# A change to a kernel

A Trainium2 kernel in raw Bass. Each change is traced through the code before it is run; then its result is given, and at the end why.

## The inputs

From the reference program:

~~~python
kernel_name = 'mk_seq_postln_d2_jaxref_r8_9ad444'
~~~

The reference program's inputs, by name, type and shape:

~~~text
L0_attn_hidden_states: float32 [1, 1024, 512]
L0_attn_w_in: float32 [1284, 512]
L0_attn_conv_w: float32 [768, 4]
L0_attn_conv_b: float32 [768]
L0_attn_A_log: float32 [4]
L0_attn_D: float32 [4]
L0_attn_dt_bias: float32 [4]
L0_attn_w_out: float32 [512, 512]
L0_attn_ln1_w: float32 [512]
L0_attn_ln2_w: float32 [512]
L0_attn_gate_w: float32 [1792, 512]
L0_attn_up_w: float32 [1792, 512]
L0_attn_down_w: float32 [512, 1792]
L0_ffn_W_gate: float32 [1376, 512]
L0_ffn_W_up: float32 [1376, 512]
L0_ffn_W_down: float32 [512, 1376]
L1_attn_weight_qkv: float32 [6144, 512]
L1_attn_weight_proj: float32 [512, 4096]
L1_ffn_gate_w: float32 [512, 8]
L1_ffn_up_w: float32 [512, 1024]
L1_ffn_down_w: float32 [1024, 512]
L1_ffn_fc1_w: float32 [512, 256]
L1_ffn_fc2_w: float32 [256, 512]
L1_ffn_expert_w: float32 [256, 256]
L1_ffn_ln_gamma: float32 [512]
L1_ffn_ln_beta: float32 [512]
~~~

## The kernel

This version passes the check below. Parts that the changes do not touch are left out, as marked.

~~~python
import concourse.bass as bass
from concourse import mybir
P = 128
T = 1024
D = 512
NT = T // P
KD = D // P
HALF = 512
NH = 4
NCONV = 6
TAPS = 4
MIX_BANKS = (3, 4, 5, 7)
# ... lines 13 to 26 left out
    def __init__(self, layer, first, tiles, final, attention=False):
        self.layer, self.first, self.tiles, self.final = layer, first, tiles, final
# ... lines 29 to 33 left out
        self.opening = self.gated and first == 0
# ... lines 35 to 54 left out
        self.at = tile - block.first
        self.slot = tile % 2
def plan():
# ... lines 58 to 64 left out
        b.group0, b.down0, b.norm0, b.rstd0, b.split0 = groups, downs, norms, scales, splits
# ... lines 66 to 80 left out
    ssd = Block("SSD", 0, 0, True)
    ssd.norm0 = 0
    for i, b in enumerate(blocks):
        b.group1 = b.group0 + 2 * b.straight
        before = blocks[i - 1] if i else ssd
# ... lines 86 to 101 left out
    for other in "MFE":
# ... lines 103 to 112 left out
def heir(layer, tile):
# ... lines 114 to 117 left out
    other = "F" if layer == "M" else "E"
    return other, tile % 2 if (tile + 2 - TILES[layer]) % 2 != tile % 2 else tile + 2 - TILES[layer]
def sevens(layer, tile):
    return layer in "MF" and tile >= 4
def seven_use(layer, tile):
    slot = tile % 2
    return tile // 2 - 2 if layer == "M" else 5 + tile // 2 - 2
def build_program(nc, t):
    blocks, units = plan()
    here = [16512]
    def place(name, shape, dtype=F32, at=None):
        size = 4
        for n in shape:
            size *= n
        if at is None:
            at = here[0]
            here[0] = at + (size + 31) // 32 * 32
        return nc.alloc_sbuf_tensor_at(name, [P, *shape], dtype, offset=at), at + (size + 31) // 32 * 32
    xres, _ = place("xres", [NT, D])
    xT_hi_at = here[0]
    xT_hi, _ = place("xT_hi", [KD, T], F32R)
    xT_lo_at = here[0]
    xT_lo, _ = place("xT_lo", [KD, T], F32R)
    mix_at = here[0]
    mix, _ = place("mix", [KD, D])
    a_lo, _ = place("a_lo", [KD, D], F32R, at=here[0] - KD * D * 4)
    here[0] += KD * D * 4
    xl_hi, e = place("xl_hi", [2, T], F32R, at=here[0] - 2 * KD * D * 4)
    xl_lo, e = place("xl_lo", [2, T], F32R, at=e)
# ... lines 147 to 151 left out
    raw.append(place("raw3", [2 * KD * P])[0])
# ... lines 153 to 156 left out
    a_hi, _ = place("a_hi", [KD, D], F32R, at=xn_at)
    assert here[0] == xn_at + KD * D * 4
    ln2, _ = place("ln2", [D])
    gamma, _ = place("gamma", [D])
    ln1, _ = place("ln1", [KD])
    beta, _ = place("beta", [D])
    ident, _ = place("ident", [P])
    tri, _ = place("tri", [P])
    after, _ = place("after", [P], F32R)
    below, _ = place("below", [P], F32R)
    ident_r, _ = place("ident_r", [P], F32R)
    ones, _ = place("ones", [P], F32R)
    conv_w, _ = place("conv_w", [NCONV, TAPS])
    conv_b, _ = place("conv_b", [NCONV])
    heads_in, _ = place("heads_in", [3, NH])
    dtw, _ = place("dtw", [KD, NH])
    dtw_hl, _ = place("dtw_hl", [KD, 2 * NH], F32R)
    gw, _ = place("gw", [KD, 8])
    gw_hl, _ = place("gw_hl", [KD, 16], F32R)
    fold = {n: place(f"fold{n}", [n])[0] for n in (NH, 8)}
    neg_A, _ = place("neg_A", [NH])
    dts = [place(f"dts{i}", [NT, NH])[0] for i in range(6)]
    dt_sp, _ = place("dt_sp", [NT, NH])
    decay, _ = place("decay", [NT, NH])
    decay_hl, _ = place("decay_hl", [NT, 2, NH], F32R)
    to_end, _ = place("to_end", [NT, NH])
    ends, _ = place("ends", [2, NT, NH])
    stat, _ = place("stat", [NT, 6])
    mv, _ = place("mv", [NT, 2])
    ve, _ = place("ve", [NT])
    ry, _ = place("ry", [NT])
    rt, _ = place("rt", [NT])
    shift, _ = place("shift", [BATCH])
    top8, _ = place("top8", [NT, 8])
    route, _ = place("route", [NT])
    spare, _ = place("spare", [3])
    act_spare, _ = place("act_spare", [1])
    region = here[0]
    xBC, e = place("xBC", [NCONV, T + TAPS - 1], at=region)
    z, e_z = place("z", [NH, T], at=e)
    acc = [None, None]
    acc[0], e = place("acc0", [T], at=e_z)
    acc[1], e = place("acc1", [T], at=e)
# ... lines 200 to 203 left out
    r_row, e = place("r_row", [2, HALF], at=e)
    e_mix = e
    x_f, _ = place("x_f", [KD, T], at=xT_lo_at)
    wv_hi, _ = place("wv_hi", [NKV, D], F32R, at=mix_at)
    wv_lo, _ = place("wv_lo", [NKV, D], F32R, at=wv_at)
    wps_lo, _ = place("wps_lo", [NKV, D], F32R, at=wps_at)
    wps_hi = []
    for i in range(NKV):
        if i < SPARE_WPS:
            w, e_mix = place(f"wps_hi{i}", [D], F32R, at=e_mix)
        else:
            w, _ = place(f"wps_hi{i}", [D], F32R, at=xT_hi_at + (i - SPARE_WPS) * D * 4)
        wps_hi.append(w)
    atri, e = place("atri", [2 * NH, P], F32R, at=e_z)
    Xdt, e = place("Xdt", [2, NH, P], at=e)
    assert e <= e_z + 2 * T * 4
    wo_hi, e = place("wo_hi", [KD, D], F32R, at=e_z + 2 * T * 4)
# ... lines 221 to 232 left out
    MAXT = max(b.tiles for b in blocks if b.gated)
    hT, _ = place("hT", [MAXT, T], at=region)
    h_lo, e = place("h_lo", [MAXT, T], F32R, at=region)
# ... lines 236 to 250 stand in the diff
        up_odd[i], e = place(f"up_odd{i}", [HALF], at=e)
    sg = up_odd
    ux_at = e
# ... lines 254 to 260 left out
    hE, _ = place("hE", [8, T], at=region)
    hE_lo, e = place("hE_lo", [8, T], F32R, at=region)
    hE_hi, e = place("hE_hi", [4, T], F32R, at=e)
# ... lines 264 to 268 left out
    for i in range(2):
        sgE[i], e = place(f"sgE{i}", [HALF], at=e)
    e2_lo, e = place("e2_lo", [2, D], F32R, at=e)
    end = max(end, e)
    e2_hi, _ = place("e2_hi", [2, D], F32R, at=raw3_at)
    ex, _ = place("ex", [2, 2 * P + D], at=wdE_lo_at + 4 * D * 4)
    ex_lo, _ = place("ex_lo", [2, 2 * P + D], F32R, at=wdE_lo_at + 4 * D * 4)
    ex_hi, _ = place("ex_hi", [2, 2 * P + D], F32R, at=wdE_hi_at + 4 * D * 4)
    assert end <= nc.sbuf_usable_end, end
    bank = [nc.alloc_psum_tensor(f"bank{i}", [P, 512], F32) for i in range(8)]
# ... lines 279 to 291 stand in the diff
        gate_mm up_mm act_done h_done split_hi split_lo down_mm r_done
        mixhl_hi mixhl_lo gateT_mm gateT_done logits_mm route_done route_mm routed_done rstd_done beta_done r2_done ht_done x_added out_done out_sent0 out_sent1""".split()
    S = {n: nc.alloc_semaphore(n) for n in names}
    def wait(e, name, value):
        if isinstance(value, int) and value <= 0:
            return
        e.wait_ge(S[name], value)
    def tok(i):
        return bass.ds(i * P, P)
# ... lines 301 to 304 left out
    def halves(x, k, odd):
        return x[:, 2 * k:2 * k + 2, :].rearrange("p k (q e n) -> p k e q n", q=NT // 2, e=2)[:, :, odd]
    def quarters(x):
        return x.rearrange("p k (q n) -> p k q n", q=NT // 2)
    def of_bank(i):
        return bank[i][:, :].rearrange("p (q n) -> p q n", q=NT // 2)
    def of_h(u, odd):
        return hT[:, u.at, :].rearrange("p (q e n) -> p e q n", q=NT // 2, e=2)[:, odd]
    def top_of(b, first, stop):
        if not b.moe:
            return h_hi[:, first:stop, :]
        return xT_hi[:, :, :] if first else hE_hi[:, :, :]
# ... lines 317 to 319 left out
    with block:
        @block.sync
        def _(sp):
# ... lines 323 to 333 left out
            def load_xT(half, pair):
                at, cols = slice(2 * pair, 2 * pair + 2), slice(half * HALF, (half + 1) * HALF)
# ... lines 336 to 399 left out
        def _(pool):
# ... lines 401 to 412 left out
            for cols in (NH, 8):
                pool.tensor_tensor(fold[cols][0:2 * cols, :], ident[0:2 * cols, 0:cols], ident[0:2 * cols, cols:2 * cols],
                                   ALU.add).then_inc(S["consts"], 1)
            def lo(slot, use, src, hi, dst):
                pool.wait_ge(S[f"w_hi{slot}"], use + 1)
                pool.tensor_tensor(dst, src, hi.bitcast(F32), ALU.subtract).then_inc(S[f"w_lo{slot}"], 1)
# ... lines 419 to 429 left out
            def step(ins):
                steps[0] += 1
                ins.then_inc(S["pool_sum"], 1)
                pool.wait_ge(S["pool_sum"], steps[0])
            def sums(layer, tile):
# ... lines 435 to 440 left out
                pool.tensor_tensor(w[:, 2, :], w[:, 0, :], w[:, 2, :], ALU.subtract).then_inc(S[f"sums{s}"], 1)
# ... lines 442 to 475 left out
            def add_x(c):
                pool.wait_ge(S["ht_done"], c + 1)
                for i in range(2):
                    at = slice(i * 2 * P, (i + 1) * 2 * P)
                    ins = pool.tensor_tensor(xres[:, c, at], xres[:, c, at], rb[c % 2][:, at], ALU.add)
# ... lines 481 to 484 left out
            for s in range(2):
                lo_up("M", s)
# ... lines 487 to 502 left out
            def split_lo(b, i):
# ... lines 504 to 507 left out
                pool.tensor_tensor(dst[:, first:stop, at], src[:, first:stop, at],
                                   top_of(b, first, stop)[:, :, at].bitcast(F32), ALU.subtract).then_inc(S["split_lo"], 1)
# ... lines 510 to 516 left out
            def mix_rest():
                pool.wait_ge(S["mixhl_hi"], 1)
                for k in range(KD):
                    ins = pool.tensor_tensor(a_lo[:, k, :], mix[:, k, :], a_hi[:, k, :].bitcast(F32), ALU.subtract)
                ins.then_inc(S["mixhl_lo"], 1)
            for b in blocks:
# ... lines 523 to 534 left out
                if b.moe:
                    pool.wait_ge(S["ex_hi"], 1)
                    for k in range(2):
                        ins = pool.tensor_tensor(ex_lo[:, k, :], ex[:, k, :], ex_hi[:, k, :].bitcast(F32), ALU.subtract)
# ... lines 539 to 549 left out
                for p in range(b.straight // 2 if b.gated else 0):
                    if p == 0 and b.pending is not None and b.pending.layer == "SSD":
# ... lines 552 to 557 left out
                    for s in range(2):
                        following = heir(b.layer, b.first + 2 * p + s)
                        if following is not None and not sevens(*following):
                            rest_of(*following)
                if b.seven:
# ... lines 563 to 565 left out
                    if b.final:
                        rest_of(*own)
                        if b.layer == "F":
# ... lines 569 to 574 left out
                elif not b.attention:
                    for i in range(2, 4) if b.opening else ():
                        split_lo(b, i)
                    if b.opening:
# ... lines 579 to 582 left out
        def _(act):
            def copy(dst, src, name):
                return act.activation(dst, src, ACT.Copy).then_inc(S[name], 1)
            def hi(slot, use, src, dst):
                wait(act, f"raw_in{slot}", 16 * (use + 1))
                copy(dst, src, f"w_hi{slot}")
# ... lines 589 to 598 left out
            def hi_sums(layer, tile):
                if sevens(layer, tile):
                    s = tile % 2
                    wait(act, f"sums{s}", 2 * seven_use(layer, tile) + 2)
                    copy(ux_hi[s][:, :, :, :].rearrange("p a k n -> p a (k n)"), rx[s][:, :, :], f"ux_hi{s}")
            def hi_down(b, p):
                n = b.pairs[p]
                hi(2, down_use(blocks, b, p), raw[2][:, 0:n * D].rearrange("p (k n) -> p k n", k=n),
                   (wdE_hi if b.moe else wd_hi)[:, 2 * p:2 * p + n, :])
# ... lines 608 to 613 stand in the diff
                wait(act, f"xT_in{2 * half + k // 2}", 16)
                at = slice(half * HALF, (half + 1) * HALF)
                act.activation(xT_hi[:, k, at], x_f[:, k, at], ACT.Copy, scale=ln1[:, k:k + 1]).then_inc(S["x1_hi"], 1)
            def diagonal(half):
# ... lines 618 to 622 left out
            def row(half):
                act.wait_ge(S["r1_mm"], half + 1)
                copy(r_row[:, half, :], bank[4 + half][:, :], "r1_row")
# ... lines 626 to 638 left out
            def z_silu(g):
                piece, half, f = P1[g]
                act.wait_ge(S["p1_done"], g + 1)
                zt = z[:, 2 * piece + f - NCONV, half * HALF:(half + 1) * HALF]
                act.activation(zt, zt, ACT.Silu)
            def top_wv():
                act.wait_ge(S["wv_in"], 16)
                for i in range(0, NKV, 2):
                    copy(wv_hi[:, i:i + 2, :], wv[:, i:i + 2, :], "wv_hi")
            def top_wps(start, stop):
                for i in range(start, stop):
                    act.wait_ge(S[f"wp_added{i // (NKV // 2)}"], 48)
                    copy(wps_hi[i][:, :], wps[:, i, :], "wps_hi")
# ... lines 652 to 665 left out
            for half in range(2):
                act.wait_ge(S["dtT_mm"], half + 1)
                copy(xn[half][0:2 * NH, :], bank[6 + half][0:2 * NH, :], "dtT_done")
# ... lines 669 to 698 left out
            for s in range(2):
                hi_up("M", s)
# ... lines 701 to 703 left out
            def evac_mix(start):
                for n in range(start, start + 2):
                    act.wait_ge(S["mix_mm"], n + 1)
                    copy(mix[:, n, :], bank[MIX_BANKS[n]][:, :], "mix_done")
# ... lines 708 to 713 left out
            def turned(c):
                act.wait_ge(S["xbt_mm"], c + 1)
                wait(act, "s_mm", c - 1)
                copy(Bt[:, c % 2, :], bank[6][:, P:2 * P], "bt_done")
# ... lines 718 to 737 left out
            def y_top(c):
                act.wait_ge(S["y_done"], c + 1)
                wait(act, "o_mm", c)
                copy(y_hi[:, :, :], y[:, :, :], "yhi_done")
# ... lines 742 to 745 left out
            for c in range(NT):
# ... lines 747 to 753 left out
                    evac_mix(2)
                    hi_wout(0)
                    hi_wout(1)
                if 1 <= c < NT - 1:
                    age(c)
# ... lines 759 to 764 stand in the diff
                src = bank[(g - b.group0) % 4] if b.layer == "E" else bank[2 * par]
                act.activation((sgE if b.moe else sg)[par][:, :], src[:, :], ACT.Relu if b.layer == "E" else ACT.Silu
                               ).then_inc(S["act_done"], 1)
            def split_hi(b, i):
# ... lines 769 to 776 left out
                else:
                    wait(act, "h_done", b.group1 - (0 if q >= 2 else 2))
                copy(top_of(b, first, stop)[:, :, at], (hE if b.moe else hT)[:, first:stop, at], "split_hi")
# ... lines 780 to 782 left out
            def normalize(b, q, u):
                src = xres[:, 4 * q + u, :]
                act.activation(src, src, ACT.Identity, scale=ry[:, u:u + 1], bias=shift[:, u:u + 1]
                               ).then_inc(S["xn_done"], 1)
# ... lines 787 to 796 left out
                               bias=shift[:, slot:slot + 1]).then_inc(S["out_done"], 1)
            def normalize_half(b, q):
                scales(b, q)
# ... lines 800 to 809 stand in the diff
                ssd = pending is not None and pending.layer == "SSD"
                activate(b, g, 0)
# ... lines 812 to 817 stand in the diff
                        evac_hi(b.norm0 - 4 + u, 4 + u, 6 + u)
                activate(b, g + 1, 1)
# ... lines 820 to 831 stand in the diff
                if last_pair:
                    for i in range(2):
                        split_hi(b, i)
                if following[0] is not None:
                    act.wait_ge(S["up_mm"], last + 1)
# ... lines 837 to 839 left out
                if following[1] is not None:
                    wait(act, "up_mm", last + 2)
                    hi_up(*following[1])
                    hi_sums(*following[1])
            def expert_up(b, pending):
                for i in range(8):
                    activate(b, b.group0 + i, i % 2)
                    if i == 0:
                        normalize_half(pending, 1)
                        act.wait_ge(S["lat_in"], 32)
                        copy(ex_hi[:, :, :], ex[:, :, :], "ex_hi")
                    if i in (2, 3):
                        for u in range(2):
                            evac_hi(b.norm0 - 8 + 2 * i + u, 2 * i + u, 6 + u)
# ... lines 854 to 862 left out
                for half in range(2):
                    act.wait_ge(S["gateT_mm"], half + 1)
                    copy(xn[half][0:16, :], bank[4 + half][0:16, :], "gateT_done")
                for n in range(2):
                    act.wait_ge(S["e2_mm"], n + 1)
                    copy(e2_hi[:, n, :], bank[6 + n][:, :], "e2_hi")
# ... lines 869 to 872 left out
                for i in range(4):
                    act.wait_ge(S["xl_mm"], i + 1)
                    copy(xl_hi[:, i % 2, (i // 2) * HALF:(i // 2 + 1) * HALF], bank[i][:, :], "xl_hi")
# ... lines 876 to 888 left out
            def unit(b, u):
# ... lines 890 to 893 left out
                copy(of_h(u, 0), of_bank(b0), "top_done")
# ... lines 895 to 900 left out
                if u.former is not None:
                    act.wait_ge(S["odd_done"], u.former.index + 1)
                copy(up_odd[u.bank][:, :], bank[b2][:, :], "fifth_done")
# ... lines 904 to 909 left out
                copy(of_h(u, 1), of_bank(b0), "second_done")
# ... lines 911 to 920 left out
            for b in blocks:
# ... lines 922 to 932 left out
                if b.seven:
                    own = heir(b.layer, b.units[-1].tile)
                    act.wait_ge(S["m4_mm"], b.units[-1].index + 1)
                    hi_up(*own)
                    hi_sums(*own)
                    if b.final:
# ... lines 939 to 944 stand in the diff
                    continue
                if b.opening:
# ... lines 947 to 952 stand in the diff
                    routed(1)
                    for i, group in enumerate(OUT_GROUPS):
                        for tile in OUT_GROUPS[i + 1] if i < 2 else (6, 7) if i == 2 else ():
# ... lines 956 to 960 left out
                if b.attention:
                    normalize_half(pending, 1)
                    for tile in range(4, NT):
                        evac_hi(pending.norm0 + tile, tile, 6 + tile % 2)
                    normalize_half(b, 0)
                    for tile in range(4):
                        evac_hi(b.norm0 + tile, tile, 6 + tile % 2)
                if b.opening:
# ... lines 969 to 972 left out
        def _(dve):
            base = [0]
            n = [0]
            def link(ins, between=None):
                n[0] += 1
                ins.then_inc(S["dve_step"], 1)
                if between is not None:
                    between()
                dve.wait_ge(S["dve_step"], base[0] + n[0])
# ... lines 982 to 992 left out
            def begin_norm(kind, srcs, ready=None, slot=0):
                at = slice(slot, slot + len(srcs))
                for i, src in enumerate(srcs):
                    if ready is not None:
                        ready(i)
                    ins = dve.bn_stats(stat[:, slot + i, :], src)
                link(ins)
# ... lines 1000 to 1002 left out
                link(ins)
                mean, under = mv[:, at, 0], mv[:, at, 1]
                if kind == "rms":
                    link(dve.tensor_tensor(rt[:, at], mean, mean, ALU.mult))
                    link(dve.tensor_tensor(rt[:, at], rt[:, at], under, ALU.add))
                    under = rt[:, at]
                link(dve.tensor_scalar(ve[:, at], under, EPS, RSQRT_SCALE, ALU.add, ALU.mult))
            def finish_norm(m, slot=0, shifted=False, between=lambda k: None, done=None):
                at = slice(slot, slot + m)
                y, v, w = ry[:, at], ve[:, at], rt[:, at]
                link(dve.tensor_scalar(y.bitcast(I32), v.bitcast(I32), -0.5, RSQRT_GUESS, ALU.mult, ALU.add),
                     lambda: between(0))
                link(dve.tensor_tensor(w, y, y, ALU.mult), lambda: between(1))
                link(dve.tensor_tensor(w, w, v, ALU.mult), lambda: between(2))
                link(dve.scalar_tensor_tensor(out=w, in0=w, scalar=-1.25 / LEAD, in1=w, op0=ALU.add, op1=ALU.mult),
                     lambda: between(3))
                link(dve.scalar_tensor_tensor(out=y, in0=w, scalar=1.875 / LEAD, in1=y, op0=ALU.add, op1=ALU.mult),
                     lambda: between(4))
                link(dve.tensor_tensor(w, y, y, ALU.mult), lambda: between(5))
                link(dve.tensor_tensor(w, w, v, ALU.mult), lambda: between(6))
                ins = dve.scalar_tensor_tensor(out=y, in0=w, scalar=3 / LEAD ** 2, in1=y, op0=ALU.subtract, op1=ALU.mult)
                if done is not None:
                    ins.then_inc(S[done], 1)
                    return
                link(ins, lambda: between(7))
# ... lines 1028 to 1030 left out
            def evac_lo(j, tile, bk):
                dve.wait_ge(S["xT_hi_done"], j + 1)
                dve.tensor_tensor(xT_lo[:, :, tok(tile)], bank[bk][:, :].rearrange("p (k n) -> p k n", k=KD),
                                  xT_hi[:, :, tok(tile)].bitcast(F32), ALU.subtract
                                  ).then_inc(S["xT_lo_done"], 1)
            def scaled(src, i, u, gain, tr):
                wait(dve, "tr_mm", tr)
                dve.scalar_tensor_tensor(out=xn[u][:, :], in0=src, scalar=ry[:, i:i + 1], in1=gain[:, :],
                                         op0=ALU.mult, op1=ALU.mult).then_inc(S["xn_done"], 1)
            def lo_win(piece):
                s = piece % 2
                dve.wait_ge(S[f"w_hi{s}"], piece // 2 + 1)
                dve.tensor_tensor(up_lo[s][:, :, :, :], raw[s][:, :].rearrange("p (a k n) -> p a k n", a=2, k=KD),
                                  up_hi[s][:, :, :, :].bitcast(F32), ALU.subtract).then_inc(S[f"w_lo{s}"], 1)
            def x_lo(half, k):
                at = slice(half * HALF, (half + 1) * HALF)
                dve.wait_ge(S["x1_hi"], KD * half + k + 1)
                dve.scalar_tensor_tensor(out=xT_lo[:, k, at], in0=x_f[:, k, at], scalar=ln1[:, k:k + 1],
                                         in1=xT_hi[:, k, at].bitcast(F32), op0=ALU.mult, op1=ALU.subtract
                                         ).then_inc(S["x1_lo"], 1)
            def row_factors(half, between):
# ... lines 1052 to 1056 left out
                finish_norm(BATCH, slot=first, between=between, done="r1_done")
            def evac_p1(g):
# ... lines 1059 to 1062 left out
                out = (xBC[:, i, TAPS - 1 + half * HALF:TAPS - 1 + (half + 1) * HALF] if i < NCONV
                       else z[:, i - NCONV, half * HALF:(half + 1) * HALF])
# ... lines 1065 to 1074 left out
            for w, w_hl, cols in ((dtw, dtw_hl, NH), (gw, gw_hl, 8)):
                link(dve.tensor_copy(w_hl[:, :, 0:cols], w[:, :, :]))
                dve.tensor_tensor(w_hl[:, :, cols:2 * cols], w[:, :, :], w_hl[:, :, 0:cols].bitcast(F32), ALU.subtract
# ... lines 1078 to 1165 left out
            def lo_wout(i):
                s = 2 + i
                wait(dve, f"w_hi{s}", 1)
                dve.tensor_tensor(wo_lo[:, 2 * i:2 * i + 2, :], raw[s][:, :].rearrange("p (k n) -> p k n", k=2),
                                  wo_hi[:, 2 * i:2 * i + 2, :].bitcast(F32), ALU.subtract).then_inc(S[f"w_lo{s}"], 1)
            dve.wait_ge(S["end_exp"], 1)
            dve.tensor_tensor(to_end[:, :, :], ends[:, 0, :, :], dt_sp[:, :, :], ALU.mult).then_inc(S["to_end_done"], 1)
            def add_h(c):
                dve.wait_ge(S["o_mm"], c + 1)
                wait(dve, "x_added", c - 1)
                wait(dve, "xn_done", c - 1)
                dve.tensor_tensor(rb[c % 2][:, :], bank[5 if c < NT - 1 else 4][:, :], xres[:, c, :], ALU.add).then_inc(S["ht_done"], 1)
# ... lines 1178 to 1198 left out
            def y_sum(c):
# ... lines 1200 to 1202 left out
                dve.tensor_tensor(y[:, :, :], by_head(bank[3][:, :]), xsD[:, :, :], ALU.add).then_inc(S["y1_done"], 1)
            def y_gated(c):
                dve.wait_ge(S["y1_done"], c + 1)
                dve.tensor_tensor(y[:, :, :], y[:, :, :], z[:, :, tok(c)], ALU.mult).then_inc(S["y_done"], 1)
            def new_state(c):
# ... lines 1208 to 1212 left out
                dve.tensor_tensor(state[:, :, :], state[:, :, :], by_head(bank[4][:, :]), ALU.add
# ... lines 1214 to 1244 left out
            def product(b, g, par, tile, half):
                dve.wait_ge(S["act_done"], g + 1)
                dve.wait_ge(S["up_mm"], g + 1)
                src = bank[(g - b.group0) % 4] if b.layer == "E" else bank[2 * par + 1]
                dve.tensor_tensor((hE if b.moe else hT)[:, tile, half * HALF:(half + 1) * HALF],
                                  (sgE if b.moe else sg)[par][:, :], src[:, :], ALU.mult).then_inc(S["h_done"], 1)
            def lo_down(b, p):
# ... lines 1252 to 1255 left out
                dve.tensor_tensor(low[:, at, :], raw[2][:, 0:n * D].rearrange("p (k n) -> p k n", k=n),
                                  high[:, at, :].bitcast(F32), ALU.subtract).then_inc(S["w_lo2"], 1)
            def latent():
                for n in range(2):
                    dve.wait_ge(S["e2_hi"], n + 1)
                    dve.tensor_tensor(e2_lo[:, n, :], bank[6 + n][:, :], f32(e2_hi[:, n, :]), ALU.subtract
                                      ).then_inc(S["e2_lo"], 1)
                for i in range(4):
                    at = slice((i // 2) * HALF, (i // 2 + 1) * HALF)
                    dve.wait_ge(S["xl_hi"], i + 1)
                    dve.tensor_tensor(xl_lo[:, i % 2, at], bank[i][:, :], f32(xl_hi[:, i % 2, at]), ALU.subtract
                                      ).then_inc(S["xl_lo"], 1)
            def evac_pending(pending):
                if pending.layer != "SSD":
                    for u in range(2):
                        evac_lo(pending.norm0 + 4 + u, 4 + u, 6 + u)
                for u in range(2):
# ... lines 1273 to 1325 stand in the diff
                    product(b, b.group0 + i, i % 2, i % 4, i // 4)
                    if i in (2, 3):
                        for u in range(2):
                            evac_lo(b.norm0 - 8 + 2 * i + u, 2 * i + u, 6 + u)
# ... lines 1330 to 1333 left out
                for i in range(8, 16):
# ... lines 1335 to 1338 left out
                    dve.wait_ge(S["xn_done"], pending.norm0 + tile + 1)
                    dve.tensor_tensor(xres[:, tile, :], xres[:, tile, :], beta[:, :], ALU.add).then_inc(S["beta_done"], 1)
            def unit(b, u):
# ... lines 1342 to 1344 left out
                even, odd, up = of_h(u, 0), of_h(u, 1), of_row(up_odd[u.bank])
                dve.wait_ge(S["m2_mm"], u.index + 1)
                dve.wait_ge(S["top_done"], u.index + 1)
                dve.tensor_tensor(even, even, of_bank(b1), ALU.add).then_inc(S["c11_done"], 1)
                dve.wait_ge(S["m3_mm"], u.index + 1)
                dve.wait_ge(S["second_done"], u.index + 1)
                dve.tensor_tensor(odd, odd, of_bank(b2), ALU.add).then_inc(S["c12_done"], 1)
                dve.wait_ge(S["m7_mm"], u.index + 1)
                dve.wait_ge(S["fifth_done"], u.index + 1)
                dve.tensor_tensor(up, up, of_bank(b0), ALU.add).then_inc(S["c22_done"], 1)
                dve.wait_ge(S["c22_done"], u.index + 1)
                dve.wait_ge(S["g12_done"], u.index + 1)
                dve.tensor_tensor(odd, odd, up, ALU.mult).then_inc(S["odd_done"], 1)
# ... lines 1358 to 1361 left out
                dve.tensor_tensor(even, even, of_bank(b0), ALU.mult).then_inc(S["even_done"], 1)
            def kept(b, tile):
                if b.fresh and b.pending.layer == "SSD":
                    dve.wait_ge(S["x_added"], tile + 1)
                elif b.fresh:
                    dve.wait_ge(S["xn_done"], b.pending.norm0 + tile + 1)
            def down_mid(b, tile, u):
                dve.wait_ge(S["down_mm"], b.down0 + tile + 1)
                kept(b, tile)
                at = bass.ds(tile, 1)
                out = bank[b.out_bank(tile)]
                dve.tensor_tensor(xres[:, at, :], xres[:, at, :], out[:, :].unsqueeze(1), ALU.add
                                  ).then_inc(S["r_done"], 1)
            def down_norm(b, q):
                def rests(a, tiles):
                    for tile in tiles:
                        evac_lo(a.norm0 + tile, tile, 6 + tile % 2)
                def add(i):
# ... lines 1380 to 1387 left out
                    kept(b, tile)
                    at = bass.ds(tile, 1)
                    dve.tensor_tensor(xres[:, at, :], xres[:, at, :], bank[b.out_bank(tile)][:, :].unsqueeze(1), ALU.add
# ... lines 1391 to 1393 left out
                begin_norm("layer", [xres[:, 4 * q + i, :] for i in range(4)], add)
                wait(dve, "xn_done", b.norm0 + 4 * q)
                finish_norm(4, shifted=True)
            def down_out(b, i):
                outer, inner = OUT_GROUPS[i - 1] if i else (), OUT_GROUPS[i] if i < len(OUT_GROUPS) else ()
                m = len(outer)
                def ready(k):
# ... lines 1401 to 1403 left out
                    if k >= m:
# ... lines 1405 to 1408 left out
                        dve.tensor_tensor(rb[u][:, :], bank[4 + u][:, :], rb[u][:, :], ALU.add
                                          ).then_inc(S["r_done"], 1)
                        dve.wait_ge(S["r_done"], b.down0 + tile + 1)
                def centred(k):
                    if k < len(inner):
                        u = inner[k] % 2
                        dve.scalar_tensor_tensor(out=rb[u][:, :], in0=rb[u][:, :], scalar=mv[:, m + k, 0:1],
                                                 in1=gamma[:, :], op0=ALU.subtract, op1=ALU.mult)
                begin_norm("layer", [xres[:, tile, :] for tile in outer] + [rb[tile % 2][:, :] for tile in inner], ready)
# ... lines 1418 to 1422 left out
                for k, tile in enumerate(inner):
                    dve.scalar_tensor_tensor(out=xres[:, tile, :], in0=rb[tile % 2][:, :], scalar=ry[:, m + k:m + k + 1],
                                             in1=xres[:, tile, :], op0=ALU.mult, op1=ALU.add).then_inc(S["r2_done"], 1)
# ... lines 1426 to 1433 left out
            def routing():
# ... lines 1435 to 1437 left out
                link(ins)
                dve.tensor_tensor(route[:, :], top8[:, :, 0], top8[:, :, 1], ALU.add).then_inc(S["route_done"], 1)
            for b in blocks:
                if not b.attention:
                    up_phase(b)
# ... lines 1443 to 1452 stand in the diff
                elif b.moe:
                    for i in range(len(OUT_GROUPS) + 1):
                        down_out(b, i)
# ... lines 1456 to 1459 left out
        def _(pe):
            def mm3(out, s_hi, s_lo, m_hi, m_lo, first, last, onto=False):
                pe.matmul(out, s_hi, m_hi, start=first, stop=False, skip_group_check=onto)
                pe.matmul(out, s_hi, m_lo, start=False, stop=False, skip_group_check=onto)
                return pe.matmul(out, s_lo, m_hi, start=False, stop=last, skip_group_check=onto)
# ... lines 1465 to 1470 stand in the diff
            def turn_pair(a, q, first_bank=6):
                for u in range(2):
                    tile = 2 * q + u
                    j = a.norm0 + tile
# ... lines 1475 to 1480 stand in the diff
                    ins.then_inc(S["tr_mm"], 1)
            def p1_group(g):
                piece, half, f = P1[g]
                s, at = piece % 2, slice(half * HALF, (half + 1) * HALF)
# ... lines 1485 to 1488 left out
                for k in range(KD):
                    if g in (0, 4):
                        pe.wait_ge(S["x1_lo"], KD * half + k + 1)
                    ins = mm3(bank[P1_BANKS[g]][:, :], up_hi[s][:, f, k, :], up_lo[s][:, f, k, :],
                              xT_hi[:, k, at], xT_lo[:, k, at], k == 0, k == KD - 1)
# ... lines 1494 to 1498 left out
            def thin(w_hl, out, cols, name, half):
                at = slice(half * HALF, (half + 1) * HALF)
                for k in range(KD):
                    pe.matmul(out[0:2 * cols, :], w_hl[:, k, :], xT_hi[:, k, at], start=k == 0, stop=False)
                    ins = pe.matmul(out[0:2 * cols, :], w_hl[:, k, :], xT_lo[:, k, at], start=False, stop=k == KD - 1)
# ... lines 1504 to 1614 left out
            def group(b, g, par, s, half, between=None):
# ... lines 1616 to 1625 left out
                ins.then_inc(S["up_mm"], 1)
            def pair(b, p, pending=None):
                g = b.group0 + 4 * p
                if pending is not None:
                    wait(pe, "xT_lo_done", b.norm0 - NT // 2)
                pe.wait_ge(S["w_lo0"], use(b.layer, b.first + 2 * p) + 1)
                ssd = pending is not None and pending.layer == "SSD"
# ... lines 1633 to 1643 left out
                if pending is not None:
                    wait(pe, "xT_lo_done", b.norm0)
# ... lines 1646 to 1654 left out
            def expert_up(b, pending):
                wait(pe, "xT_lo_done", b.norm0 - NT // 2)
                for i in range(8):
# ... lines 1658 to 1660 left out
                    if i == 4:
                        wait(pe, "xT_lo_done", b.norm0)
# ... lines 1663 to 1665 left out
                    plain(tile, half, i % 4).then_inc(S["up_mm"], 1)
# ... lines 1667 to 1688 left out
                for i in range(8, 16):
# ... lines 1690 to 1695 left out
                    plain(tile, half, i % 4).then_inc(S["up_mm"], 1)
            def seven(u, number):
# ... lines 1698 to 1700 left out
                def tokens(k, odd):
                    return tuple(x[:, k, :].rearrange("p (q e n) -> p e q n", q=NT // 2, e=2)[:, odd] for x in (xT_hi, xT_lo))
                def x_sum(i, k):
                    return tuple(x[i][:, k, :].rearrange("p (q n) -> p q n", q=NT // 2) for x in (xs_hi, xs_lo))
# ... lines 1705 to 1715 left out
            def fourth(b, u):
                pe.wait_ge(S["c22_done"], u.index + 1)
                if u.tile == 4:
                    wait(pe, "xs_lo_done4", 1 + (b.layer == "F"))
                seven(u, 4)
            def unit(b, u, former):
                opening = u.tile == 4
                layers = 1 + (b.layer == "F")
# ... lines 1724 to 1726 left out
                if u.former is not None:
                    pe.wait_ge(S["even_done"], u.former.index + 1)
                seven(u, 1)
                if former is not None:
                    fourth(b, former)
                pe.wait_ge(S[f"ux_lo{u.slot}"], seven_use(b.layer, u.tile) + 1)
                if opening:
# ... lines 1734 to 1739 left out
                if opening:
                    wait(pe, "xs_lo_done2", layers)
# ... lines 1742 to 1745 left out
                if opening:
                    wait(pe, "xs_lo_done3", layers)
                seven(u, 7)
            def down(b, tile, part=None):
                at = tok(tile)
                first, n = 0, KD if b.attention else b.tiles
                if part == "early":
                    n = b.tiles - 1
                    wait(pe, "even_done", b.units[-1].index)
                elif part == "late":
                    first = b.tiles - 1
                if b.attention:
                    wait(pe, "xT_lo_done", b.norm0 - NT + tile + 1)
                else:
                    pe.wait_ge(S["split_lo"], b.split_of(tile, part == "early"))
# ... lines 1761 to 1766 left out
                if part != "late":
                    wait(pe, "r_done", b.down0 + tile - len(b.out_banks) + 1)
                s_hi, s_lo = (xT_hi, xT_lo) if b.attention else (h_hi, h_lo)
# ... lines 1770 to 1772 left out
                for k in range(first, n):
# ... lines 1774 to 1778 left out
                    ins = mm3(bank[b.out_bank(tile)][:, :], s_hi[:, k, at], s_lo[:, k, at],
                              w_hi[:, k, :], w_lo[:, k, :], k == 0, part != "early" and k == n - 1)
                if part != "early":
                    ins.then_inc(S["down_mm"], 1)
            for b in blocks:
# ... lines 1784 to 1792 left out
                    wait(pe, "mixhl_lo", 1)
                else:
                    wait(pe, "w_lo2", down_use(blocks, b, len(b.pairs)))
# ... lines 1796 to 1801 stand in the diff
                    for tile in (1, 2):
                        down(b, tile, "early")
                    for tile in range(3):
# ... lines 1805 to 1812 left out
def lay_out(a):
# ... lines 1814 to 1831 left out
    out = {
        "x": f["L0_attn_hidden_states"][0],
        "xT": by_partition(f["L0_attn_hidden_states"][0].T),
        "ln1": cont(f["L0_attn_ln1_w"].reshape(KD, P).T),
        "w_in": cont(tiles.reshape(5, 2, P, KD * P).transpose(0, 2, 1, 3).reshape(5, P, 2 * KD * P)),
        "dtw": by_partition(w_in[2 * d_inner + 2 * d_xb:].T),
        "conv_w": cont(f["L0_attn_conv_w"].reshape(NCONV, P, TAPS).transpose(1, 0, 2)),
        "conv_b": cont(f["L0_attn_conv_b"].reshape(NCONV, P).T),
        "heads": np.stack([f["L0_attn_A_log"], f["L0_attn_D"], f["L0_attn_dt_bias"]]),
        "w_out": cont(rows(f["L0_attn_w_out"].T)),
        "gains": np.stack([f["L0_attn_ln2_w"], f["L1_ffn_ln_gamma"], f["L1_ffn_ln_beta"]]),
        "up_M": up(f["L0_attn_gate_w"], f["L0_attn_up_w"]),
        "down_M": cont(rows(f["L0_attn_down_w"].T)),
        "up_F": up(pad_rows(f["L0_ffn_W_gate"]), pad_rows(f["L0_ffn_W_up"])),
        "down_F": cont(rows(pad_rows(f["L0_ffn_W_down"].T))),
        "up_E": up(np.concatenate([f["L1_ffn_up_w"].T[:4 * P], f["L1_ffn_fc1_w"].T, f["L1_ffn_up_w"].T[4 * P:]])),
        "down_E": rows(f["L1_ffn_down_w"]),
        "gw": by_partition(f["L1_ffn_gate_w"]),
        "expert": by_partition(f["L1_ffn_expert_w"].T),
# ... lines 1851 to 1857 left out
def kernel(**inputs):
# ... lines 1859 to 1864 left out
    t["out"] = nc.dram_tensor("out", (T, D), F32, kind="ExternalOutput").ap()
    build_program(nc, t)
    r = run_bass_kernel_spmd(nc, [{"in_" + k: v for k, v in arrays.items()}], core_ids=[0])
    return r.results[0]["out"].reshape(1, T, D)
~~~

## The check

Each version is built for the chip and then run in the instruction-level simulator with its race detector on. The run must end, and the outputs must be finite and agree with the reference within bounds. A version can fail by a data race, a semaphore race, a deadlock, NaN or inf, wrong values, a read of memory that it has not written, or a refusal by the build. The simulator fills memory that was never written with NaN and refuses most reads of bytes that still belong to an earlier tile. The race detector takes semaphore waits and drains, with what follows from them, as order. Queue order serves between TensorE's matmuls and transposes, except in the row-tile case below; on another engine it does not order a compute instruction's write after an earlier compute instruction's read, whatever the distance. It also counts as data races, when nothing orders them, two engines on one PSUM bank and 32-partition quadrant, reads included; two matmuls from different row tiles of one tiling mode into one bank and quadrant; and two Pool instructions in which different Q7 cores both read or both write the same 16 partitions, the cores being counted from each operand's start partition. A wait on an engine's compute instruction covers its earlier compute instructions. Most reads of SBUF or PSUM bytes last written under another tensor's name are refused, padding included.

## Change 1, to the kernel above

~~~diff
--- before.py
+++ after.py
@@ -236,15 +236,15 @@
     h_hi, e = place("h_hi", [MAXT, T], F32R, at=e)
     wd_hi, e = place("wd_hi", [MAXT, D], F32R, at=e)
     wd_lo, e_t = place("wd_lo", [MAXT, D], F32R, at=e)
-    xs_hi, xs_lo, part, rest = ([None] * 3 for _ in range(4))
+    xs_hi, xs_lo, part = ([None] * 3 for _ in range(3))
     e = e_t
     for i in range(3):
         part[i], _ = place(f"part{i}", [2, HALF], at=e)
         xs_lo[i], e = place(f"xs_lo{i}", [2, HALF], F32R, at=e)
-        rest[i], _ = place(f"rest{i}", [2, HALF], at=e)
+    x_half = [place("x_half0", [KD, HALF], at=mix_at + KD * D * 4)[0], place("x_half1", [KD, HALF], at=e)[0]]
+    for i in range(3):
         xs_hi[i], e = place(f"xs_hi{i}", [2, HALF], F32R, at=e)
-    part4, _ = place("part4", [KD, T], at=xT_lo_at)
-    rest4, _ = place("rest4", [KD, T], at=xT_hi_at)
+    part.append(place("part3", [2, HALF], at=e - 2 * HALF * 4)[0])
     up_odd = [None, None]
     up_odd_at = e
     for i in range(2):
@@ -279,13 +279,13 @@
     names = """small_in ln1_in xT_in0 xT_in1 xT_in2 xT_in3 x1_hi x1_lo r1_done diag_done r1_mm r1_row x_in0 x_in1 x_in2 x_in3 lat_in wv_in gains_in
         raw_in0 raw_in1 raw_in2 raw_in3 w_hi0 w_hi1 w_hi2 w_hi3 w_lo0 w_lo1 w_lo2 w_lo3 wp_first wp_added0 wp_added1 wv_hi wv_lo wps_hi wps_lo
         consts pads small_split dve_step pool_step
-        xn_done tr_mm xT_hi_done xT_lo_done
+        xn_done tr_mm xT_hi_done xT_lo_done x_kept
         ex_hi ex_lo e2_mm e2_hi e2_lo xl_mm xl_hi xl_lo p1_mm p1_done conv_tap conv_done conv_silu dtT_mm dtT_done dt_mm dt_v dt_exp
         a_done end_mm end_exp mix_mm mix_done
         to_end_done atri_done xbt_mm bt_done xdt_done xs_done g_mm d_mm e_mm expd_done expe_done
         cs_done xsd_done att_done y_mm s_mm y1_done y_done yhi_done ylo_done
         aged_done state_done o_mm
-        sums0 sums1 ux_hi0 ux_hi1 ux_lo0 ux_lo1 pool_sum xs_sum1 xs_sum2 xs_sum3 xs_sum4 xs_hi_done1 xs_hi_done2 xs_hi_done3 xs_hi_done4
+        sums0 sums1 ux_hi0 ux_hi1 ux_lo0 ux_lo1 pool_sum xs_sum1 xs_sum2 xs_sum4 xs_hi_done1 xs_hi_done2 xs_hi_done3 xs_hi_done4
         xs_lo_done1 xs_lo_done2 xs_lo_done3 xs_lo_done4
         m1_mm m2_mm m3_mm m4_mm m5_mm m6_mm m7_mm top_done fifth_done second_done
         c11_done c12_done c22_done g11_done g12_done even_done odd_done
@@ -608,6 +608,9 @@
             def evac_hi(j, tile, bk):
                 act.wait_ge(S["tr_mm"], j + 1)
                 copy(xT_hi[:, :, tok(tile)], bank[bk][:, :].rearrange("p (k n) -> p k n", k=KD), "xT_hi_done")
+            def keep(j, tile, bk):
+                act.wait_ge(S["xT_lo_done"], j + 1)
+                copy(x_half[tile // 4][:, :, tok(tile % 4)], bank[bk][:, :].rearrange("p (k n) -> p k n", k=KD), "x_kept")
             act.preload_act_table(ACT.Silu)
             hi_win(0)
             def x_hi(half, k):
@@ -759,6 +762,8 @@
                 if c >= 4:
                     evac_hi(c - 4, c - 4, 7)
                 y_top(c)
+                if c >= 4:
+                    keep(c - 4, c - 4, 7)
             def activate(b, g, par):
                 wait(act, "gate_mm" if b.mats == 2 else "up_mm", g + 1)
                 wait(act, "h_done", g - 1)
@@ -800,10 +805,13 @@
                 for tile in range(4 * q, 4 * q + 4):
                     normalize(b, tile // 4, tile % 4)
             def sum_hi(b, i):
-                wait(act, f"xs_sum{i}", 1 + (b.layer == "F"))
+                wait(act, "xs_sum4", 2 * (1 + (b.layer == "F")))
                 if i == 4:
-                    copy(halves(xT_hi, 0, 1), halves(part4, 0, 1), "xs_hi_done4")
+                    wait(act, "up_mm", b.group1)
+                    copy(halves(xT_hi, 0, 1), quarters(part[3][:, :, :]), "xs_hi_done4")
                 else:
+                    if i == 3:
+                        wait(act, "xs_lo_done4", 1 + (b.layer == "F"))
                     copy(xs_hi[i - 1][:, :, :], part[i - 1][:, :, :], f"xs_hi_done{i}")
             def pair(b, p, following, pending=None, last_pair=False):
                 g = b.group0 + 4 * p
@@ -812,6 +820,8 @@
                 if ssd:
                     for i in (NT - 4, NT - 3):
                         evac_hi(i, i, 6 + i % 2)
+                    for i in (NT - 4, NT - 3):
+                        keep(i, i, 6 + i % 2)
                 elif pending is not None:
                     normalize_half(pending, 1)
                     for u in range(2):
@@ -820,12 +830,14 @@
                 if pending is not None:
                     for u in range(2):
                         evac_hi(b.norm0 - 2 + u, NT - 2 + u, (6 if ssd else 4) + u)
+                    for tile in range(NT - 2 if ssd else NT - 4, NT):
+                        keep(b.norm0 - NT + tile, tile, (4 if tile >= NT - 2 and not ssd else 6) + tile % 2)
                 hi_down(b, p)
                 if ssd:
                     act.wait_ge(S["x_added"], NT)
                     copy(a_hi[:, :, :], mix[:, :, :], "mixhl_hi")
                 if b.opening and p == 1:
-                    for i in range(1, 4):
+                    for i in range(1, 3):
                         sum_hi(b, i)
                 last = g + 2
                 activate(b, last, 0)
@@ -939,6 +951,8 @@
                         normalize_half(b, 0)
                         for tile in range(4):
                             evac_hi(b.norm0 + tile, tile, 6 + tile % 2)
+                            for kept in (tile - 1, tile) if b.layer == "M" and tile % 2 else ():
+                                keep(b.norm0 + kept, kept, 6 + kept % 2)
                         if b.layer == "F":
                             for tile in (2, 3):
                                 hi_up("E", tile)
@@ -947,6 +961,7 @@
                     for i in range(2, 4):
                         split_hi(b, i)
                     sum_hi(b, 4)
+                    sum_hi(b, 3)
                 if b.moe:
                     act.wait_ge(S["route_done"], 1)
                     routed(0)
@@ -1273,53 +1288,39 @@
                     evac_lo(pending.norm0 + NT - 2 + u, NT - 2 + u, (6 if pending.layer == "SSD" else 4) + u)
             def f32(x):
                 return x.bitcast(F32)
-            def x_sums(b):
-                one, two, other = quarters(part[0][:, :, :]), quarters(part[1][:, :, :]), quarters(rest[0][:, :, :])
-                dve.wait_ge(S["xT_lo_done"], b.norm0)
-                dve.tensor_tensor(one, f32(halves(xT_hi, 0, 1)), f32(halves(xT_hi, 0, 0)), ALU.subtract)
-                link(dve.tensor_tensor(other, f32(halves(xT_lo, 0, 1)), f32(halves(xT_lo, 0, 0)), ALU.subtract))
-                dve.tensor_tensor(one, one, other, ALU.add).then_inc(S["xs_sum1"], 1)
-                wait(dve, "xs_sum1", 1 + (b.layer == "F"))
-                link(dve.tensor_tensor(two, f32(halves(xT_hi, 1, 1)), one, ALU.subtract))
-                dve.tensor_tensor(two, two, f32(halves(xT_lo, 1, 1)), ALU.add).then_inc(S["xs_sum2"], 1)
-            def x_third(b):
-                three, other = quarters(part[2][:, :, :]), quarters(rest[2][:, :, :])
-                dve.tensor_tensor(three, f32(halves(xT_hi, 1, 1)), f32(halves(xT_hi, 0, 1)), ALU.subtract)
-                link(dve.tensor_tensor(other, f32(halves(xT_lo, 1, 1)), f32(halves(xT_lo, 0, 1)), ALU.subtract))
-                dve.tensor_tensor(three, three, other, ALU.add).then_inc(S["xs_sum3"], 1)
-            def x_fourth(b):
-                wait(dve, "up_mm", b.group1)
-                wait(dve, "xs_sum3", 1 + (b.layer == "F"))
-                four, other = halves(part4, 0, 1), halves(rest4, 0, 1)
-                wait(dve, "xs_lo_done2", 1 + (b.layer == "F"))
-                dve.tensor_tensor(four, f32(halves(xT_hi, 1, 0)), quarters(f32(xs_hi[1][:, :, :])), ALU.subtract)
-                link(dve.tensor_tensor(other, f32(halves(xT_lo, 1, 0)), quarters(f32(xs_lo[1][:, :, :])), ALU.subtract))
-                dve.tensor_tensor(four, four, other, ALU.add).then_inc(S["xs_sum4"], 1)
+            def x_sums(b, half):
+                wait(dve, "x_kept", b.norm0 - (0 if half else NT // 2))
+                even, odd = (x_half[half][:, :, :].rearrange("p k (q e n) -> p k e q n", q=2, e=2)[:, :, e] for e in range(2))
+                one, two, three, four = (quarters(x[:, :, :])[:, :, 2 * half:2 * half + 2, :] for x in part)
+                done = 2 * (b.layer == "F") + half + 1
+                dve.tensor_tensor(one, odd[:, 0:2], even[:, 0:2], ALU.subtract).then_inc(S["xs_sum1"], 1)
+                dve.wait_ge(S["xs_sum1"], done)
+                dve.tensor_tensor(two, odd[:, 2:4], one, ALU.subtract).then_inc(S["xs_sum2"], 1)
+                dve.tensor_tensor(three, odd[:, 2:4], odd[:, 0:2], ALU.subtract)
+                dve.wait_ge(S["xs_sum2"], done)
+                dve.tensor_tensor(four, even[:, 2:4], two, ALU.subtract).then_inc(S["xs_sum4"], 1)
             def x_rest(b, i):
                 wait(dve, f"xs_hi_done{i}", 1 + (b.layer == "F"))
                 if i == 4:
-                    dve.tensor_tensor(halves(xT_lo, 0, 1), halves(part4, 0, 1), f32(halves(xT_hi, 0, 1)), ALU.subtract
+                    dve.tensor_tensor(halves(xT_lo, 0, 1), quarters(part[3][:, :, :]), f32(halves(xT_hi, 0, 1)), ALU.subtract
                                       ).then_inc(S["xs_lo_done4"], 1)
                 else:
                     dve.tensor_tensor(xs_lo[i - 1][:, :, :], part[i - 1][:, :, :], f32(xs_hi[i - 1][:, :, :]),
                                       ALU.subtract).then_inc(S[f"xs_lo_done{i}"], 1)
             def pair(b, p, pending=None):
                 g = b.group0 + 4 * p
-                if b.opening and p == 1:
-                    x_sums(b)
+                if p == 1:
+                    for half in range(2):
+                        x_sums(b, half)
                 product(b, g, 0, 2 * p, 0)
-                if b.opening and p == 1:
-                    x_third(b)
                 if pending is not None:
                     evac_pending(pending)
                 product(b, g + 1, 1, 2 * p + 1, 0)
-                if b.opening and p == 1:
+                if p == 1:
                     x_rest(b, 1)
                     x_rest(b, 2)
                 lo_down(b, p)
                 product(b, g + 2, 0, 2 * p, 1)
-                if b.opening and p == 1:
-                    x_rest(b, 3)
                 product(b, g + 3, 1, 2 * p + 1, 1)
             def expert_up(b, pending):
                 for i in range(8):
@@ -1443,10 +1444,10 @@
                 if b.opening:
                     for tile in range(NT):
                         down_mid(b, tile, tile % 2)
-                        if tile == 0:
-                            x_fourth(b)
+                        if tile == 1:
+                            x_rest(b, 4)
                         if tile == 3:
-                            x_rest(b, 4)
+                            x_rest(b, 3)
                 elif not b.final:
                     for tile in range(NT):
                         down_mid(b, tile, tile % 2)
@@ -1465,6 +1466,7 @@
             def turn(j, u, bk, evacuated=None):
                 pe.wait_ge(S["xn_done"], j + 1)
                 wait(pe, "xT_lo_done", j - 1 if evacuated is None else evacuated)
+                wait(pe, "x_kept", j - 1 if evacuated is None else evacuated)
                 for k in range(KD):
                     ins = pe.transpose(bank[bk][:, k * P:(k + 1) * P], xn[u][:, k * P:(k + 1) * P], ident[:, :])
                 ins.then_inc(S["tr_mm"], 1)
@@ -1475,6 +1477,8 @@
                     pe.wait_ge(S["xn_done"], j + 1)
                     if first_bank == 6:
                         wait(pe, "xT_lo_done", j - 1)
+                        if j < 2 * NT:
+                            wait(pe, "x_kept", j - 1)
                     src = xn[u][:, :] if a.layer == "SSD" else xres[:, tile, :]
                     for k in range(KD):
                         ins = pe.transpose(bank[first_bank + u][:, k * P:(k + 1) * P], src[:, k * P:(k + 1) * P], ident[:, :])
@@ -1796,6 +1800,8 @@
                 if b.moe:
                     wait(pe, "route_done", 1)
                 begin = 0
+                if b.opening:
+                    wait(pe, "x_kept", b.norm0)
                 if b.seven:
                     down(b, 0, "early")
                     fourth(b, former)
~~~

### Trace

1. Hunks in order.
 - Placement: `rest`, `part4`, `rest4` go. `x_half0` [KD,HALF] sits at `mix_at + KD * D * 4`, `x_half1` after the three `xs_lo`, and `part3` on the bytes of `xs_hi[2]`.
 - Names: `x_kept` in, `xs_sum3` out.
 - ACT `keep`: copies a transposed PSUM bank to `x_half`.
 - ACT SSD loop: `keep(c-4, c-4, 7)`.
 - `sum_hi`: new waits, and `part[3]` as source.
 - ACT `pair`: keeps of tiles 4 to 7; `sum_hi` only 1 and 2.
 - ACT final M block: keeps of tiles 0 to 3. Opening block: `sum_hi(b, 3)` after 4.
 - DVE: `x_sums` per half, `x_third` and `x_fourth` gone, `x_rest` 4 at tile 1 and 3 at tile 3.
 - PE: `x_kept` waits in `turn`, `turn_pair` and before the opening downs.

2. Space. Before, each i took 4096 bytes for part/xs_lo and 4096 for rest/xs_hi, 24576 in all. Now it is 12288 + 8192 + 12288 = 32768. The growth is 8192 bytes in the M/F layout. The block list that gives MAXT its value and `end` maxima are left out, so the total cannot be formed; `assert end <= nc.sbuf_usable_end` stays open. `part3` at `e - 2 * HALF * 4` is exactly `xs_hi[2]`.

3. Who else owns `x_half0`'s bytes? `mix` and `a_lo` fill `mix_at` to +8192 only, and `here[0] += KD * D * 4` reserves the next 8192. `xl_hi` takes the first 8192 and `xl_lo` the second, in the expert phase. `wv_hi` may reach there. The first `keep` is at c = 4; ACT ran `evac_mix(2)` earlier, which waited `mix_mm` 4, so the mix matmuls have read `wv_hi`. Closed by `act.wait_ge(S["mix_mm"], n + 1)`.

4. `x_half1` is in the region that the SSD also uses. Its first write is `keep(4, 4, 6)` in M's pair 0, after `activate(b, g, 0)` waited on `gate_mm`. Before it, `evac_hi(4, 4, 6)` waited `tr_mm` 5, and that transpose is behind the PE's SSD work, so operands read by PE are finished. Could Pool still read `rb` in `add_x(7)`? `a_hi` at `xn_at` waits `x_added` NT, and `assert here[0] == xn_at + KD*D*4` leaves room for four rows below the region, which suggests `rb` lies there; its own placement is left out. No printed conflict.

5. Count of `x_kept`. SSD loop c = 4..7 gives 1..4; M pair 0 gives 5, 6 (tiles 4, 5) and 7, 8. The final M block adds tiles 0..3, 9..12. F pair 0 is not SSD, `range(NT - 4, NT)`, 13..16. `x_sums` for M (norm0 = 8) waits 4 and 8, for F (16) waits 12 and 16. All are met before pair 1.

6. Does `keep` deadlock? It waits `xT_lo_done` j+1.
 - M pair 0: ACT does evac_hi 4, 5, then keep 4, 5. DVE's `evac_pending` skips 4, 5 for the SSD, and tile 6's evacuation counts in order, so these evac_lo stand before pair 0 on DVE and need only `xT_hi_done` 5, 6. They pass. Tiles 6, 7 are in `evac_pending`, before `product(b, g + 1...)`; ACT's activate of g+1 precedes evac_hi 6, 7 and waits `h_done` g, which is nonpositive for g = 0.
 - F pair 0: activate g+1 waits `h_done` g, and product g precedes `evac_pending`. Good.
 - Final M: evac_hi 8, 9, then keep 8, 9; then 10, 11. The PE `turn_pair` for j = 10 already waited `xT_lo_done` 9, so DVE evacuates 8 before the PE needs ACT again. The lines of `rests` calls are left out.
 - SSD loop: where DVE does evac_lo(c-4) is left out; no printed line makes it follow a later ACT step.

7. PSUM reuse. `turn_pair` on bank 6: j = 6 waits `x_kept` 5, keep(4) being the fifth; j = 7 waits 6. j = 8 waits 7 and j = 13 waits 12, available from the final M keeps. For j >= 16 nothing is kept, and `if j < 2 * NT` avoids an unreachable value. `turn` has no such guard, but it always reads `xn[u]`, and `turn_pair` takes `xn` only for the SSD; its calls are left out. Banks 4, 5 of F's tiles 6, 7 are next written by downs, held by `wait(pe, "x_kept", b.norm0)` = 16. Pair 1 uses banks 0 to 3. ACT and DVE never overlap on a bank: `keep` waits for `xT_lo_done`. The Trainium skill's PSUM page makes two engines in one bank and quadrant an error, even for two reads, so that wait is necessary and it is there.

8. Arithmetic. `x_half[h]` holds tiles 4h..4h+3, and `q=2, e=2` gives n = 128. `even` and `odd` are [P,4,2,128]; the part slices `2*half:2*half+2` are [P,2,2,128]. one = odd01 - even01, two = odd23 - one, three = odd23 - odd01, four = even23 - two. The old code formed the same from hi plus lo, with four = even23 - (xs_hi[1] + xs_lo[1]). The values agree and skip a rounding. All fp32 SBUF operands, legal for VectorE.

9. Same-engine RAW on DVE: two reads one after `xs_sum1` >= done (M 1, 2; F 3, 4); four reads two after `xs_sum2`. The Trainium skill's VectorE page says that the drain does not make a same-engine read after write safe, and these waits supply the order. three has no increment but is covered by the later `xs_sum4`, which ACT awaits at 2 and 4.

10. In-place splits. `x_rest(1)` overwrites part[0], read by two; `x_rest(2)` overwrites part[1], read by four. Each waits `xs_hi_done{i}`, which ACT raises after `xs_sum4`. Ordered.

11. `part3` against `xs_hi[2]`. sum_hi 4 reads part3 on ACT, and x_rest 4 reads it on DVE after `xs_hi_done4`. sum_hi 3 waits `xs_lo_done4`, then writes `xs_hi[2]` whole. Both reads are ordered before the write. On F, four overwrites it after `x_kept` 12, which follows M's final norm and hence M's sevens.

12. `xT_hi` odd columns: sum_hi 4 waits `up_mm` >= group1, so the straight groups have read them; `xT_lo` follows `xs_hi_done4`. Is DVE's down loop a cycle? It does down_mid 0, 1, then x_rest 4; ACT does split_hi 2, 3, sum_hi 4, then waits for DVE in sum_hi 3. x_rest 4 needs only sum_hi 4. x_rest 3 at tile 3 follows. The PE downs need only splits. No cycle.

13. Rewriting `x_half0` in the final M block: ACT passed sum_hi's `xs_sum4` 2 before, which covers DVE's reads. `x_half1` likewise. `if p == 1` without `opening`: `sevens` begins at tile 4, so a second straight pair belongs to the opening block, and the unprinted `straight` assignment would have to contradict it.

14. Weighing. No fault is shown. The riskiest new access is `keep`'s late PSUM read of banks 6 and 7, closed by the `x_kept` waits in `turn` and `turn_pair` and by the wait before the opening downs. What stays open is the 8192-byte growth and the hidden callers. The forecast is that the version passes.

Verdict before the run: it passes the check (chance of passing: 75 in 100).

### Result

The version passed the check. It also gave the right result on a Trainium2 chip.

## Why change 1 passed

A near version failed with a data race:

~~~text
PsumBankConflict: PSUM bank conflict (core 0): DVE READ(bank7) and the earlier Activation READ(bank7) both use PSUM bank 7, partitions 0-31, and nothing orders them: the earlier instruction is Activation instruction #155 and engine DVE is only synchronized with Activation instructions through #154.
Prior Instruction I-1115 : ACT Activation wait:S[tr_mm]>=1 out=[dt.float32@x_half0_154_set:[[2048, 128], [512, 4], [1, 128]]] in=[dt.float32@bank7_set:[[512, 128], [1, 512]], 0, 1, 0] func=ActivationFunctionType.Copy  update:S[x_kept]++1
[cut]
~~~

From that version to this one:

~~~diff
--- before.py
+++ after.py
@@ -610,5 +610,5 @@
                 copy(xT_hi[:, :, tok(tile)], bank[bk][:, :].rearrange("p (k n) -> p k n", k=KD), "xT_hi_done")
             def keep(j, tile, bk):
-                act.wait_ge(S["tr_mm"], j + 1)
+                act.wait_ge(S["xT_lo_done"], j + 1)
                 copy(x_half[tile // 4][:, :, tok(tile % 4)], bank[bk][:, :].rearrange("p (k n) -> p k n", k=KD), "x_kept")
             act.preload_act_table(ACT.Silu)
@@ -762,6 +762,7 @@
                 if c >= 4:
                     evac_hi(c - 4, c - 4, 7)
+                y_top(c)
+                if c >= 4:
                     keep(c - 4, c - 4, 7)
-                y_top(c)
             def activate(b, g, par):
                 wait(act, "gate_mm" if b.mats == 2 else "up_mm", g + 1)
@@ -951,6 +952,6 @@
                         for tile in range(4):
                             evac_hi(b.norm0 + tile, tile, 6 + tile % 2)
-                            if b.layer == "M":
-                                keep(b.norm0 + tile, tile, 6 + tile % 2)
+                            for kept in (tile - 1, tile) if b.layer == "M" and tile % 2 else ():
+                                keep(b.norm0 + kept, kept, 6 + kept % 2)
                         if b.layer == "F":
                             for tile in (2, 3):
~~~

The riskiest place is `keep`, a second ACT read of a PSUM bank that DVE also reads. After `evac_hi`, DVE's `evac_lo` waits only for `xT_hi_done` and reads the same bank.

In the near version `keep` waited for `tr_mm`, which `evac_hi` had already met. The message names the ACT copy into `x_half0` with `wait:S[tr_mm]>=1` as Activation #155, against a DVE read of bank7. DVE was ordered only through #154, likely `evac_hi`. The DVE instruction is cut from the message and is likely `evac_lo` of tile 0.

The deciding rule is that two engines may not be in one bank and quadrant unordered, reads included. The task's check, the message and the Trainium skill's PSUM page all state it.

Here `act.wait_ge(S["xT_lo_done"], j + 1)` puts the copy after DVE's read. PE then may not refill the bank before the copy: `turn` and `turn_pair` wait for `x_kept`, and `wait(pe, "x_kept", b.norm0)` guards the opening downs. That wait is 16 for F, where tiles 6 and 7 lie in banks 4 and 5.

Moving `keep` behind `y_top`, and pairing the keeps in the final M block, likely spares ACT a stall on DVE. Whether the old places would have failed with the new wait is not run.

The trace in hindsight. Step 7 decided it: `keep` waits for `xT_lo_done`, so ACT and DVE do not meet on a bank, and PE waits for `x_kept`. A slip, in step 12: "The PE downs need only splits". The printed lines also wait for `r_done`, `w_lo2` and `x_kept`; none of these closes a cycle, because `w_lo2` and `x_kept` are raised by the end of the pairs, before DVE's down loop, and for `r_done` `x_rest(b, 4)` needs only ACT's `sum_hi` 4, and `x_rest(b, 3)` needs `sum_hi` 3, which waits for that earlier `x_rest(b, 4)`. Steps 2, 3, 4, 6, 7 and 13 rest partly on left-out lines: the `end` maxima, the branch that calls `evac_mix(2)`, the place of `rb`, DVE's SSD evacuations, the `turn` calls and `straight`. The pass settles that the 8192 added bytes fit and that these hidden callers neither race nor deadlock under the check.

To carry over. When a change adds a second read of a PSUM bank on one engine while another engine evacuates that bank, check that the new read is ordered against the other engine's evacuation (here it waits for it), not just after the producer, and that the bank's next writer waits for the new read.
